# A change to a kernel

A Trainium2 kernel in raw Bass. Each change is traced through the code before it is run; then its result is given, and at the end why.

## The inputs

From the reference program:

~~~python
kernel_name = 'mk_decoder_postln_d4_seqx_r8_d5ea24'
~~~

The reference program's inputs, by name, type and shape:

~~~text
x: float32 [32, 64, 128]
ctx_1024: float32 [32, 64, 128]
mask_1x1xSxS2_bk0: bool [1, 1, 64, 64]
mask_Bx1x1xS2_ik0: int32 [32, 1, 1, 64]
mask_1x1xSxS2_ik0: int32 [1, 1, 64, 64]
L0_attn_wq: float32 [128, 128]
L0_attn_bq: float32 [128]
L0_attn_wk: float32 [128, 128]
L0_attn_bk: float32 [128]
L0_attn_wv: float32 [128, 128]
L0_attn_bv: float32 [128]
L0_attn_wo: float32 [128, 128]
L0_attn_bo: float32 [128]
L0_xattn_Wq_c: float32 [128, 128]
L0_xattn_bq_c: float32 [128]
L0_xattn_Wk_s: float32 [128, 128]
L0_xattn_bk_s: float32 [128]
L0_xattn_Wv_s: float32 [128, 128]
L0_xattn_bv_s: float32 [128]
L0_xattn_Wq_s: float32 [128, 128]
L0_xattn_bq_s: float32 [128]
L0_xattn_Wk_c: float32 [128, 128]
L0_xattn_bk_c: float32 [128]
L0_xattn_Wv_c: float32 [128, 128]
L0_xattn_bv_c: float32 [128]
L0_xattn_Wg: float32 [128, 256]
L0_xattn_bg: float32 [128]
L0_ffn_wqkv: float32 [2, 128, 1536]
L0_ffn_q_scale: float32 [2, 64]
L0_ffn_k_scale: float32 [2, 64]
L0_ffn_wo: float32 [2, 512, 128]
L0_ffn_ln_g: float32 [2, 128]
L0_ffn_ln_b: float32 [2, 128]
L0_ffn_w1: float32 [2, 128, 682]
L0_ffn_b1: float32 [2, 682]
L0_ffn_w2: float32 [2, 341, 128]
L0_ffn_b2: float32 [2, 128]
L1_attn_wq: float32 [1024, 128]
L1_attn_w_kv_down: float32 [64, 128]
L1_attn_w_k_up: float32 [1024, 64]
L1_attn_w_v_up: float32 [1024, 64]
L1_attn_wo: float32 [128, 1024]
L1_xattn_Wq: float32 [128, 128]
L1_xattn_Wk: float32 [128, 128]
L1_xattn_Wv: float32 [128, 128]
L1_xattn_Wo: float32 [128, 128]
L1_xattn_bo: float32 [128]
L1_ffn_Wr: float32 [8, 128]
L1_ffn_br: float32 [8]
L1_ffn_W1: float32 [8, 512, 128]
L1_ffn_b1: float32 [8, 512]
L1_ffn_W2: float32 [8, 128, 512]
L1_ffn_b2: float32 [8, 128]
L2_attn_Wq: float32 [128, 128]
L2_attn_bq: float32 [128]
L2_attn_Wk: float32 [128, 128]
L2_attn_bk: float32 [128]
L2_attn_Wv: float32 [128, 128]
L2_attn_bv: float32 [128]
L2_attn_Wo: float32 [128, 128]
L2_attn_bo: float32 [128]
L2_xattn_Wq: float32 [128, 128]
L2_xattn_bq: float32 [128]
L2_xattn_Wk: float32 [128, 128]
L2_xattn_bk: float32 [128]
L2_xattn_Wv: float32 [128, 128]
L2_xattn_bv: float32 [128]
L2_xattn_Wo: float32 [128, 128]
L2_xattn_bo: float32 [128]
L2_ffn_gate_w: float32 [128, 8]
L2_ffn_gate_b: float32 [8]
L2_ffn_w1: float32 [8, 128, 512]
L2_ffn_b1: float32 [8, 512]
L2_ffn_w2: float32 [8, 512, 128]
L2_ffn_b2: float32 [8, 128]
L3_attn_Wq: float32 [128, 128]
L3_attn_bq: float32 [128]
L3_attn_Wk: float32 [128, 128]
L3_attn_bk: float32 [128]
L3_attn_Wv: float32 [128, 128]
L3_attn_bv: float32 [128]
L3_attn_Wo: float32 [128, 128]
L3_attn_bo: float32 [128]
L3_attn_token_positions: int32 [256]
L3_xattn_Wq: float32 [128, 128]
L3_xattn_bq: float32 [128]
L3_xattn_Wk: float32 [128, 128]
L3_xattn_bk: float32 [128]
L3_xattn_Wv: float32 [128, 128]
L3_xattn_bv: float32 [128]
L3_ffn_kernel: bfloat16 [128, 128]
L3_ffn_input_scale: float32 [1]
L3_ffn_kernel_scale: float32 [1]
L3_ffn_bias: bfloat16 [128]
~~~

## The kernel

This version passes the check below. Parts that the changes do not touch are left out, as marked.

~~~python
from contextlib import ExitStack
import numpy as np
import concourse.bass as bass
from concourse import mybir
F32 = mybir.dt.float32
BF16 = mybir.dt.bfloat16
# ... lines 7 to 12 stand in the diff
ds = bass.ds
P = 128
B, S, D = 32, 64, 128
TILES = B * S // P
SEQS = P // S
STREAMS = (0, 1)
TURNS = TILES // 2
GROUPS = TILES // 4
GT = 512
H8, HD8 = 16, 8
HID = 341
HCH = [128, 128, 85]
EXP = 8
# ... lines 26 to 31 stand in the diff
BLOCKS = 12
(L0_ATTN, L0_CROSS, F0_ATTN, F0_GLU, F1_ATTN, F1_GLU, L1_ATTN, L1_CROSS, L1_MOE,
 L2_ATTN, L2_CROSS, L2_MOE, L3_ATTN, L3_CROSS, L3_FP8) = range(15)
PHASES = [1, 2, 6, 7, 8, 9, 10, 11, 12, 13, 14, 15][BLOCKS - 1]
# ... lines 36 to 38 left out
PREFIX = {L0_ATTN: "a0", L0_CROSS: "x0", L1_CROSS: "x1", L2_ATTN: "a2", L2_CROSS: "x2", L3_ATTN: "a3", L3_CROSS: "x3"}
# ... lines 40 to 80 left out
def program(nc, packs, dram, out):
    with ExitStack() as ctx:
        def sb(name, shape, dt=F32):
# ... lines 84 to 89 stand in the diff
        weights = {n: sb("w_" + n, [P if n == "scales" else ap.shape[0], ap.shape[1]]) for n, (ap, _) in packs.items()
                   if n not in ("moe1", "moe2", "alibi", "a2", "a3", "x3", "x1", "x2", "m2rows", "scales")}
        experts = sb("experts", [P, packs["moe1"][0].shape[1]])
        weights["moe1"] = weights["moe2"] = experts
        LATE = {"fa0": ("a2", "a3", "x3"), "fa1": ("x1", "x2"), "x0": ("m2rows",)}
        for early, late in LATE.items():
            first = 0
            for n in late:
                rows, cols = packs[n][0].shape
                weights[n] = weights[early][0:rows, first:first + cols]
                first += cols
        def part(pack, name):
            first, cols = packs[pack][1][name]
            return weights[pack][:, first:first + cols]
        ident = part("const", "ident")
        ones_row = sb("ones_row", [1, P])
# ... lines 106 to 122 left out
        def big(s, k, cols=1024):
# ... lines 124 to 150 left out
        ps = [ctx.enter_context(nc.psum_tensor(f"ps{s}", [P, 4, 512], F32)) for s in STREAMS]
        def bank(s, b, lo=0, hi=512):
            return ps[s][:, b, lo:hi]
        def pair(s, b):
            return ps[s][:, b:b + 2, :].rearrange("p a n -> p (a n)")
        signal = {n: sem(n) for n in FIRES}
        tile_done = sem("tile_done")
        setup_done = sem("setup_done")
        x_loaded, ctx_loaded, out_stored = sem("x_loaded"), sem("ctx_loaded"), sem("out_stored")
        loaded = {n: sem("loaded_" + n) for n in packs}
        masks_loaded = sem("masks_loaded")
# ... lines 162 to 173 stand in the diff
            fires = sorted(FIRES[name])
            return 16 * fires.index(ph) + s + 1 + v
        def tiles_done(ph, v, s):
# ... lines 177 to 185 left out
            def tile(self, s):
                return self.v + s
# ... lines 188 to 197 left out
        def piped3(eng, phases, body):
            body(None, None, Turn(eng, phases[0], 0))
            body(None, Turn(eng, phases[0], 0), Turn(eng, phases[0], 1))
            for n, ph in enumerate(phases):
                with eng.Fori(0, TURNS - 2) as turn:
                    body(Turn(eng, ph, turn), Turn(eng, ph, turn + 1), Turn(eng, ph, turn + 2))
                following = [Turn(eng, phases[n + 1], k) if n + 1 < len(phases) else None for k in range(2)]
                body(Turn(eng, ph, TURNS - 2), Turn(eng, ph, TURNS - 1), following[0])
                body(Turn(eng, ph, TURNS - 1), following[0], following[1])
        def mm(o, lhsT, rhs, start=True, stop=True):
            return nc.tensor.matmul(o, lhsT, rhs, start=start, stop=stop, skip_group_check=True)
# ... lines 209 to 570 left out
        def values64(s):
            return big(s, 7, VALUES64).rearrange("p (b c a d) -> p b c a d", b=SEQS, c=8, a=2)
# ... lines 573 to 623 left out
        def wide_tensor(pe):
# ... lines 625 to 646 left out
                def turn(t, s, source, done, first=0):
                    for j in range(8):
                        last = nc.tensor.transpose(pair(s, first)[:, j * P:(j + 1) * P], source[:, j * P:(j + 1) * P], ident)
                    last.then_inc(signal[done], 1)
# ... lines 651 to 762 left out
                else:
                    piped3(pe, (ph,), three)
            return run
        def wide_scalar(act):
            def run(ph):
                heads = wide_heads(ph)
                half = heads // 2
                def queries(t, first):
                    for s in STREAMS:
                        t.wait("q_turned", s)
                        nc.scalar.copy(queryT(s), pair(s, first)).then_inc(signal["qT_ready"], 1)
                def values(t, first):
                    for s in STREAMS:
                        t.wait("v_projected", s)
                        for par in range(2):
                            rows = slice(par * S, (par + 1) * S)
# ... lines 779 to 1046 left out
                def body(back, front):
                    if back:
                        gated(back)
                    if front:
                        normal(front)
                    if back:
                        finish_vector(back, lambda s: bank(s, 3, 0, P), inner if ph == F0_GLU else state,
                                      outer=ph == F1_GLU, src=inner)
# ... lines 1055 to 1072 left out
                def body(tail, middle, front):
                    if front:
                        for s in STREAMS:
                            if middle:
                                middle.wait("scores_ready", s)
                            stage_pool(front, s, state, context=True)
                    if tail:
                        for s in STREAMS:
                            norm_pool(tail, s)
# ... lines 1082 to 1159 left out
                def turned(t, s):
                    t.wait("probs_turned", s)
                    nc.scalar.copy(both_probsT(s), bank(s, 2, P, 2 * P)).then_inc(signal["probsT_ready"], 1)
# ... lines 1163 to 1268 left out
        def carver():
            used = [0]
            def carve(cols, rows=P, dt=F32):
                words = cols if dt == F32 else -(-cols // (2 if dt == BF16 else 4))
                used[0] += words
                assert used[0] <= 2 * SCRATCH
                view = arena[0:rows, used[0] - words:used[0]]
                return view if dt == F32 else view.bitcast(dt)
            return carve
        def group_of(x, g):
            return x[:, ds(g * 4, 4), :].rearrange("p a n -> p (a n)")
        carve = carver()
# ... lines 1281 to 1290 stand in the diff
            nc.gpsimd.tensor_copy(g_x, group_of(state, g)).then_inc(gs["g_staged"], 1)
        def group_norm_pool(pool, use, g):
            pool.wait_ge(gs["g_var"], 4 * use + 1 + g)
            nc.gpsimd.tensor_tensor(g_rstd, g_var, minus_half[:, 0:4], ALU.pow).then_inc(gs["g_rstd"], 1)
        def group_norm_vector(dve, use, g):
            for tt in range(4):
                last = nc.vector.bn_stats(g_stats[:, 6 * tt:6 * tt + 6], g_acc[:, tt * D:(tt + 1) * D])
            last.then_inc(gs["g_stats"], 1)
# ... lines 1299 to 1311 left out
        def group_turn(pe, use, g):
            pe.wait_ge(gs["g_staged"], 4 * use + 1 + g)
            for tt in range(4):
                last = nc.tensor.transpose(bank(1, 2, tt * P, (tt + 1) * P), g_x[:, tt * D:(tt + 1) * D], ident)
            last.then_inc(gs["g_turned"], 1)
        def group_logits(pe, use, g, pack, bias):
            pe.wait_ge(gs["g_xT"], 4 * use + 1 + g)
            for tt in range(4):
                o = bank(1, 3, tt * EXP, (tt + 1) * EXP)
                mm(o, g_xT[:, tt * P:(tt + 1) * P], part(pack, "wr"), stop=False)
                last = mm(o, ones_row[:, :], part("rows", bias), start=False)
            last.then_inc(gs["g_logits"], 1)
        def group_turn_scalar(act, use, g):
            act.wait_ge(gs["g_turned"], 4 * use + 1 + g)
            nc.scalar.copy(g_xT, bank(1, 2)).then_inc(gs["g_xT"], 1)
        def groups(eng, body):
# ... lines 1328 to 1450 stand in the diff
        logits_all, probs_all, rank_all, onehot_all, weighted_all, count_all = (carve(NT8) for _ in range(6))
        top_all, sum_all, inv_all, best_all, first_all, slot_all = (carve(TILES) for _ in range(6))
        onehot16, upto16, ones16 = carve(NT8, dt=BF16), carve(P, dt=BF16), carve(P, dt=BF16)
        zero512 = carve(512)
        at_slot = [carve(CAP) for _ in STREAMS]
# ... lines 1456 to 1460 left out
        cm = gate_sems
        def moe2_pool(ph):
            pool = pool_engine
# ... lines 1464 to 1470 stand in the diff
                for s in STREAMS:
                    pool.wait_ge(cm["c_dispatched"], turn * 2 + s + 1)
                    nc.gpsimd.tensor_copy(xs[s][:, :], state[:, ds(turn * 2 + s, 1), :].rearrange("p a n -> p (a n)"))\
                        .then_inc(cm["c_staged"], 1)
            pool.wait_ge(cm["c_dispatched"], 2 + TILES)
            def body(back, front):
                if back:
                    for s in STREAMS:
                        norm_pool(back, s)
            piped(pool, ph, body)
        def moe2_tensor(ph):
            pe = tensor_engine
            pe.wait_ge(loaded["moe2"], 16)
            pe.wait_ge(loaded["m2rows"], 16)
# ... lines 1485 to 1492 stand in the diff
            for t in range(TILES - 1):
                last = mm(count[:, (t + 1) * EXP:], ones16, onehot16[:, t * EXP:(t + 1) * EXP].unsqueeze(1)
# ... lines 1495 to 1507 left out
            def up(e):
                if e >= 2:
                    pe.wait_ge(cm["c_gelu"], e - 1)
                for f in range(FCH):
                    last = mm(bank(0, 2 + e % 2, f * CAP, (f + 1) * CAP),
                              part("moe2", "w1")[:, (e * FCH + f) * P:(e * FCH + f + 1) * P],
                              slotsT[:, e * CAP:(e + 1) * CAP])
                last.then_inc(cm["c_up"], 1)
# ... lines 1516 to 1543 left out
            piped(pe, ph, body)
        def moe2_scalar(ph):
# ... lines 1546 to 1552 stand in the diff
            nc.scalar.copy(slotsT.rearrange("p (a n) -> p a n", a=2), ps[0][:, 0:2, 0:320]).then_inc(cm["c_slotsT"], 1)
            for e in range(EXP):
# ... lines 1555 to 1557 left out
                for f in range(FCH):
                    last = nc.scalar.activation(hidden80[e % 2][:, f * CAP:(f + 1) * CAP],
                                                bank(0, 2 + e % 2, f * CAP, (f + 1) * CAP), ACT.Gelu_apprx_tanh,
                                                bias=part("moe2", "b1")[:, e * FCH + f:e * FCH + f + 1])
# ... lines 1562 to 1564 left out
            def body(back, front):
                if front:
                    for s in STREAMS:
                        front.wait("dispatch_turned", s)
                        nc.scalar.copy(dispatchT[s], pair(s, 2)[0:CAP, :]).then_inc(signal["dispatchT_ready"], 1)
            piped(act, ph, body)
        def moe2_vector(ph):
            dve = vector_engine
            steps = [0]
            def then(ins):
                steps[0] += 1
                ins.then_inc(cm["c_chain"], 1)
                dve.wait_ge(cm["c_chain"], steps[0])
            def tiled(x):
                return x.rearrange("p (t e) -> p t e", t=TILES)
# ... lines 1580 to 1586 stand in the diff
                return nc.vector.tensor_tensor(
                    dispatch[s].rearrange("p (e c) -> p e c", e=EXP),
# ... lines 1589 to 1595 stand in the diff
            nc.vector.memset(zero512, 0.0)
            nc.vector.memset(ones16, 1.0)
            nc.vector.tensor_copy(upto16, part("const", "upto"))
# ... lines 1599 to 1607 left out
            then(nc.vector.tensor_tensor(tiled(rank_all), tiled(rank_all), part("const", "falling").unsqueeze(1)
                                         .broadcast_to([P, TILES, EXP]), ALU.mult))
# ... lines 1610 to 1622 left out
            def body(back, front):
                if front:
                    for s in STREAMS:
                        if back:
                            back.wait("dispatch_turned", s)
                        make_dispatch(front.tile(s), s, front.v + TILES + s + 1, weighted_all)\
                            .then_inc(signal["dispatched_made"], 1)
                if back:
                    finish_vector(back, lambda s: bank(s, 0, 0, D), state)
            piped(dve, ph, body)
        carve = carver()
# ... lines 1634 to 1668 left out
        def fp8_vector(ph):
# ... lines 1670 to 1699 left out
                def then(ins, alone=False):
                    steps[0] += 1
                    assert steps[0] <= per_group
                    ins.then_inc(fs[name], 1)
                    dve.wait_ge(fs[name], g * per_group + steps[0])
                    if alone:
                        dve.nop(nofuse=True)
# ... lines 1707 to 1712 left out
            def body(g, following):
# ... lines 1714 to 1718 left out
                then = chain("f_back", g, back_steps)
# ... lines 1720 to 1730 left out
        def _(sp):
# ... lines 1732 to 1734 left out
            sp.dma_start(weights["rows"][:, :], packs["rows"][0]).then_inc(loaded["rows"], 16)
            sp.dma_start(weights["scales"][:, :], packs["scales"][0][0].partition_broadcast(P))\
                .then_inc(loaded["scales"], 16)
            sp.dma_start(own_u8[:, :], dram["own"].unsqueeze(0).broadcast_to([SEQS, S, S])).then_inc(masks_loaded, 16)
            sp.dma_start(mask_int[:, :], dram["seq"].unsqueeze(0).broadcast_to([SEQS, S, S])).then_inc(masks_loaded, 16)
            for b in range(SEQS):
                sp.dma_start(pads_int[b * S:(b + 1) * S, :, :], dram["pads"][:, b, :].partition_broadcast(S))\
                    .then_inc(masks_loaded, 16)
            sp.dma_start(ctxT[:, :, :], dram["ctxT"].rearrange("d (t p) -> d t p", p=P)).then_inc(ctx_loaded, 16)
            for n in ("x0", "fa0", "fg0", "fa1", "fg1", "a1", "moe1"):
                sp.dma_start(weights[n][:, :], packs[n][0]).then_inc(loaded[n], 16)
            for early, done in (("x0", L0_CROSS), ("fa0", F0_ATTN), ("fa1", F1_ATTN)):
                if PHASES > done + 1:
                    sp.wait_ge(tile_done, 2 + 16 * (done + 1))
                    for n in LATE[early]:
                        sp.dma_start(weights[n], packs[n][0]).then_inc(loaded[n], 16)
                        sp.wait_ge(loaded[n], 16)
            if PHASES > F1_GLU + 1:
# ... lines 1753 to 1758 stand in the diff
                sp.wait_ge(loaded["moe2"], 16)
            if PHASES > L3_CROSS + 1:
                sp.wait_ge(tile_done, 2 + 16 * (L3_CROSS + 1))
                sp.dma_start(w16, dram["kernel8"]).then_inc(loaded8, 16)
                sp.dma_start(bias8, dram["bias8"][0].partition_broadcast(P)).then_inc(loaded8, 16)
                sp.dma_start(scale8, dram["scales8"][0].partition_broadcast(P)).then_inc(loaded8, 16)
            sp.wait_ge(tile_done, 2 + 16 * PHASES)
            sp.dma_start(out.rearrange("(t p) d -> p t d", p=P), state[:, :, :]).then_inc(out_stored, 16)
            sp.wait_ge(out_stored, 16)
        @block.gpsimd
        def _(pool):
# ... lines 1770 to 1776 left out
        def _(pe):
# ... lines 1778 to 1783 left out
                        "moe2": moe2_tensor, "fp8": fp8_tensor})
        @block.scalar
        def _(act):
# ... lines 1787 to 1804 left out
                nc.vector.tensor_tensor(rope_f[l][:, :], part("const", "rope_xpos"),
                                        weights["scales"][:, l * 256:(l + 1) * 256], ALU.mult)
# ... lines 1807 to 1809 left out
            nc.vector.tensor_copy(causal16[:, :], part("const", "causal")).then_inc(setup_done, 1)
# ... lines 1811 to 1848 left out
    for _ in range(3):
# ... lines 1850 to 1854 left out
    return np.concatenate(parts, axis=1)
def constants():
    p = np.arange(P)
    causal = np.where(np.arange(S)[None, :] <= (p % S)[:, None], 0.0, NEG).astype(np.float32)
    own_head = (((p // HD8) % 8)[:, None] == np.arange(8)[None, :]).astype(np.float32)
# ... lines 1860 to 1866 stand in the diff
def chunked(w):
    n = w.shape[0] // P
# ... lines 1869 to 1873 left out
def layout(i):
    swap = np.arange(D) ^ 1
    def narrow(wq, wk, wv, wo=None, bq=None, bk=None, bv=None, rope=False):
# ... lines 1877 to 1879 left out
        if bq is not None:
            out["bv"] = bv[:, None]
            rows = [bq, bk]
# ... lines 1883 to 1889 left out
    packs = {"const": constants()}
# ... lines 1891 to 1907 left out
    for l in range(2):
# ... lines 1909 to 1911 left out
        b1 = i["L0_ffn_b1"][l]
        w2 = rows_to(i["L0_ffn_w2"][l], 3 * P)
        packs[f"fg{l}"] = {"w1": i["L0_ffn_w1"][l], "w2": chunked(w2),
                           "b1": np.concatenate([rows_to(b1[:HID], 3 * P).reshape(3, P),
                                                 rows_to(b1[HID:], 3 * P).reshape(3, P)]).T,
                           "ln": np.stack([i["L0_ffn_ln_g"][l], i["L0_ffn_ln_b"][l]], axis=1)}
    packs["a1"] = {"wqk": i["L1_attn_wq"].T, "down": i["L1_attn_w_kv_down"].T,
# ... lines 1919 to 1927 stand in the diff
    packs["moe2"] = {"w1": i["L2_ffn_w1"].transpose(1, 0, 2).reshape(D, EXP * FF),
                     "w2": i["L2_ffn_w2"].reshape(EXP, FCH, P, D).transpose(2, 0, 1, 3).reshape(P, EXP * FCH * D),
# ... lines 1930 to 1936 left out
def kernel(**inputs):
# ... lines 1938 to 1941 left out
    arrays, dram, packs = {}, {}, {}
    def declare(name, a):
        a = np.ascontiguousarray(a)
        arrays["in_" + name] = a
        return nc.dram_tensor("in_" + name, a.shape, mybir.dt.from_np(a.dtype), kind="ExternalInput").ap()
    for name, parts in layout(i).items():
        where, first = {}, 0
        for part, a in parts.items():
            where[part] = (first, a.shape[1])
            first += a.shape[1]
        whole = np.concatenate(list(parts.values()), axis=1)
        if name == "alibi":
            whole = whole.astype(i["L3_ffn_kernel"].dtype)
        packs[name] = (declare("pack_" + name, whole), where)
# ... lines 1956 to 1967 left out
~~~

## The check

Each version is built for the chip and then run in the instruction-level simulator with its race detector on. The run must end, and the outputs must be finite and agree with the reference within bounds. A version can fail by a data race, a semaphore race, a deadlock, NaN or inf, wrong values, a read of memory that it has not written, or a refusal by the build. The simulator fills memory that was never written with NaN and refuses most reads of bytes that still belong to an earlier tile. The race detector takes semaphore waits and drains, with what follows from them, as order. Queue order serves between TensorE's matmuls and transposes, except in the row-tile case below; on another engine it does not order a compute instruction's write after an earlier compute instruction's read, whatever the distance. It also counts as data races, when nothing orders them, two engines on one PSUM bank and 32-partition quadrant, reads included; two matmuls from different row tiles of one tiling mode into one bank and quadrant; and two Pool instructions in which different Q7 cores both read or both write the same 16 partitions, the cores being counted from each operand's start partition. A wait on an engine's compute instruction covers its earlier compute instructions. Most reads of SBUF or PSUM bytes last written under another tensor's name are refused, padding included.

## Change 1, to the kernel above

~~~diff
--- before.py
+++ after.py
@@ -7,6 +7,7 @@
 FP8 = mybir.dt.float8e4
 U8 = mybir.dt.uint8
 I32 = mybir.dt.int32
+U32 = mybir.dt.uint32
 ALU = mybir.AluOpType
 ACT = mybir.ActivationFunctionType
 X_AXIS = mybir.AxisListType.X
@@ -26,6 +27,9 @@
 FF = 512
 FCH = FF // P
 CAP = 80
+SORTED = TILES + EXP - 1
+SORT_GROUPS = -(-SORTED // 4)
+EXPERT_COLS = FF + FCH * D + FCH
 EPS = 1e-5
 NEG = -1e30
 OFF = -1e20
@@ -84,6 +88,8 @@
             return ctx.enter_context(nc.sbuf_tensor(name, shape, dt))
         def sem(name):
             return ctx.enter_context(nc.semaphore(name))
+        moe_in = nc.dram_tensor("moe_in", (TILES * P, D), F32).ap()
+        moe_out = nc.dram_tensor("moe_out", (SORTED * P, D), F32).ap()
         state = sb("state", [P, TILES, D])
         inner = sb("inner", [P, TILES, D])
         ctxT = sb("ctxT", [P, TILES, P])
@@ -162,12 +168,15 @@
         bias_made, bias_kept, values_blank = sem("bias_made"), sem("bias_kept"), sem("values_blank")
         tables_ready = sem("tables_ready")
         moe_sems = {n: sem(n) for n in (
-            "g_staged", "g_turned", "g_xT", "g_logits", "g_top", "g_eq", "g_rank", "g_first", "g_onehot",
-            "g_oneturned", "g_onehotT", "g_bias", "h_done", "relu_done", "ye_done", "acc_done",
-            "g_sum", "g_stats", "g_mean", "g_var", "g_rstd")}
+            "g_staged", "g_turned", "g_xT", "g_logits", "g_sum", "g_stats", "g_mean", "g_var", "g_rstd")}
         gate_sems = {n: sem(n) for n in (
             "c_logits", "c_chain", "c_shifted", "c_exp", "c_onehot", "c_counts", "c_staged", "c_made", "c_slot",
             "c_dispatched", "c_slotsT", "c_up", "c_gelu", "c_down", "c_out")}
+        sort_sems = {n: sem(n) for n in (
+            "m_turned", "m_turned_copy", "m_counted", "m_chain", "m_chosen", "m_x_stored", "m_up", "m_relu", "m_down",
+            "m_fetched", "m_copied", "m_placed")}
+        stored = [sem(f"stored{k}") for k in range(3)]
+        rows_moved = [sem(f"rows_moved{j}") for j in range(SORT_GROUPS)]
         fp_sems = {n: sem(n) for n in ("f_once", "f_chain", "f_back", "f_rounded", "f_turned", "f_turned_copy", "f_y")}
         loaded8 = sem("loaded8")
         def at(name, ph, v, s):
@@ -1281,10 +1290,6 @@
         g_x, g_xT, g_acc = carve(GT), carve(GT), carve(GT)
         NORM = 24 + 8 + 4 + 4
         g_stats, g_moments, g_var, g_rstd = carve(24), carve(8), carve(4), carve(4)
-        g_hidden = [carve(GT) for _ in range(2 * FCH)]
-        g_onehotT = carve(GT, rows=EXP)
-        g_eq, g_onehot = carve(4 * EXP), carve(4 * EXP)
-        g_max, g_first = carve(4), carve(4)
         gs = moe_sems
         def group_stage_pool(pool, ph, use, g):
             pool.wait_ge(tile_done, 2 + 16 * ph + g * 4)
@@ -1328,123 +1333,283 @@
             with eng.Fori(0, GROUPS - 1) as g:
                 body(g, g + 1)
             body(GROUPS - 1, None)
+        carve = carver()
+        carve(3 * GT + NORM)
+        m_acc = carve(TILES * D)
+        m_xT = m_gathered = carve(TILES * P)
+        m_sorted = carve(SORT_GROUPS * GT)
+        m_out = [carve(GT) for _ in range(3)]
+        m_weights = [carve(EXPERT_COLS) for _ in range(3)]
+        m_sortedT = [g_x, g_xT]
+        m_hidden_all = carve(3 * GT)
+        m_hidden = [m_hidden_all[:, k * GT:(k + 1) * GT] for k in range(3)]
+        m_onehotT = carve(TILES * P, rows=EXP)
+        m_eq, m_onehot, m_count = carve(TILES * EXP), carve(TILES * EXP), carve(TILES * EXP)
+        m_max, m_first, m_slot = carve(TILES), carve(TILES), carve(TILES)
+        m_slot32 = carve(TILES).bitcast(U32)
+        m_full, m_tiles, m_end, m_before = carve(EXP), carve(EXP), carve(EXP), carve(EXP)
+        m_over, m_upto8, m_ends = carve(EXP * TILES), carve(EXP * EXP), carve(EXP * EXP)
+        m_past = carve(SORTED * EXP)
+        m_expert = carve(SORTED)
+        m_expert32 = carve(SORTED).bitcast(I32)
+        m_onehot16, m_upto16, m_ones16 = carve(TILES * EXP, dt=BF16), carve(P, dt=BF16), carve(P, dt=BF16)
+        m_token = carve(SORTED)
+        m_token32 = carve(SORTED).bitcast(U32)
+        m_starts = carve(SORTED + 1)
+        m_quotient, m_remainder = carve(TILES), carve(TILES)
+        m_from, m_in_tile = m_out[0][:, 0:TILES * (SORTED + 1)], m_out[1][:, 0:TILES * SORTED]
+        m_place16 = m_out[2].bitcast(BF16)[:, 0:TILES * 2 * SORTED]
+        m_row16 = m_hidden_all.bitcast(BF16)[:, 0:TILES * P]
+        ms = sort_sems
+        X_TURNED, ONE_TURNED, ROWS_TURNED = 0, GROUPS, 2 * GROUPS
+        LOGITS, COUNTS, FOUND, BIASES = 1, 2, 3, 3
+        ONEHOT, PLACES, TOKENS, SUMMED = 1, 2, 3, 3
+        LAST_TILES = SORTED - 4 * (SORT_GROUPS - 1)
+        def tiles_in(j):
+            return 4 if j + 1 < SORT_GROUPS else LAST_TILES
+        def sorted_rows(x, j):
+            return x[j * GT:j * GT + tiles_in(j) * P, :].rearrange("(t p) d -> p t d", p=P)
+        def by_tile(x, j):
+            return x[:, 0:tiles_in(j) * P].rearrange("p (t d) -> p t d", d=D)
+        def moe1_sync(sp):
+            sp.wait_ge(tile_done, 2 + 16 * L1_MOE)
+            sp.dma_start(moe_in.rearrange("(t p) d -> p t d", p=P), state[:, :, :]).then_inc(ms["m_x_stored"], 16)
+            for j in range(SORT_GROUPS):
+                sp.wait_ge(ms["m_copied"], j + 1)
+                sp.dma_start(sorted_rows(moe_out, j), by_tile(m_out[j % 3], j)).then_inc(stored[j % 3], 16)
         def moe1_pool(ph):
             pool = pool_engine
-            group_stage_pool(pool, ph, 0, 0)
-            def body(g, following):
-                if following is not None:
-                    pool.wait_ge(gs["g_sum"], 1 + g)
-                    pool.nop(nofuse=True)
-                    nc.gpsimd.tensor_copy(g_x, group_of(state, following)).then_inc(gs["g_staged"], 1)
-                group_norm_pool(pool, 0, g)
-            groups(pool, body)
+            pool.wait_ge(ms["m_x_stored"], 16)
+            pool.wait_ge(ms["m_chosen"], TOKENS)
+            for i in range(SORTED):
+                nc.gpsimd.indirect_dma_start(m_sorted[:, i * P:(i + 1) * P], None, moe_in,
+                                             bass.IndirectOffsetOnAxis(m_token32[:, i:i + 1], 0))                    .then_inc(rows_moved[i // 4], 16)
+            for k in range(3):
+                pool.wait_ge(stored[k], 16 * SORT_GROUPS // 3)
+            for g in range(GROUPS + 1):
+                if g < GROUPS:
+                    for t in range(4 * g, 4 * g + 4):
+                        nc.gpsimd.indirect_dma_start(m_gathered[:, t * D:(t + 1) * D], None, moe_out,
+                                                     bass.IndirectOffsetOnAxis(m_slot32[:, t:t + 1], 0))\
+                            .then_inc(rows_moved[g], 16)
+                if g:
+                    group_norm_pool(pool, 0, g - 1)
         def moe1_tensor(ph):
             pe = tensor_engine
             pe.wait_ge(loaded["moe1"], 16)
-            def up(g, e):
+            pe.wait_ge(tile_done, 2 + 16 * ph)
+            hidden_bank = [(0, 1), (0, 2), (0, 3)]
+            turned_bank = [(1, 1), (1, 2)]
+            out_bank = [(0, 0), (1, 0)]
+            onehot_bank = [(0, 1), (0, 2), (0, 3), (1, 0)]
+            for q in range(GROUPS):
+                for k in range(4):
+                    last = nc.tensor.transpose(bank(0, q, k * P, (k + 1) * P), state[:, 4 * q + k, :], ident)
+                last.then_inc(ms["m_turned"], 1)
+            mm(bank(1, 3, 0, TILES * EXP), ones_row[:, :],
+               part("rows", "m1_br").unsqueeze(1).broadcast_to([1, TILES, EXP]), stop=False)
+            for q in range(GROUPS):
+                pe.wait_ge(ms["m_turned_copy"], X_TURNED + q + 1)
+                for t in range(4 * q, 4 * q + 4):
+                    last = mm(bank(1, 3, t * EXP, (t + 1) * EXP), m_xT[:, t * P:(t + 1) * P], part("moe1", "wr"),
+                              start=False)
+            last.then_inc(ms["m_counted"], 1)
+            pe.wait_ge(ms["m_chosen"], ONEHOT)
+            count = bank(0, 0, 0, (TILES + 1) * EXP)
+            for t in range(TILES):
+                last = mm(count[:, (t + 1) * EXP:], m_ones16, m_onehot16[:, t * EXP:(t + 1) * EXP]
+                          .unsqueeze(1).broadcast_to([P, TILES - t, EXP]), start=(t == 0), stop=False)
+                if t == 0:
+                    mm(count[:, 0:TILES * EXP], m_upto16, m_onehot16, start=False, stop=False)
+            last.then_inc(ms["m_counted"], 1)
+            pe.wait_ge(ms["m_chosen"], PLACES)
+            for q in range(GROUPS):
+                pe.wait_ge(ms["m_placed"], q + 1)
+                for t in range(4 * q, 4 * q + 4):
+                    last = mm(bank(1, 3, 0, 2 * SORTED), m_row16[:, t * P:(t + 1) * P],
+                              m_place16[:, t * 2 * SORTED:(t + 1) * 2 * SORTED],
+                              start=(t == 0), stop=(t == TILES - 1))
+            last.then_inc(ms["m_counted"], 1)
+            for q in range(GROUPS):
+                s, b = onehot_bank[q]
+                for k in range(4):
+                    t = 4 * q + k
+                    last = nc.tensor.transpose(ps[s][0:EXP, b, k * P:(k + 1) * P],
+                                               m_onehot[:, t * EXP:(t + 1) * EXP], ident)
+                last.then_inc(ms["m_turned"], 1)
+            for q in range(GROUPS):
+                s, b = onehot_bank[q]
+                pe.wait_ge(ms["m_turned_copy"], ONE_TURNED + q + 1)
+                for k in range(4):
+                    t = 4 * q + k
+                    last = mm(bank(s, b, k * D, (k + 1) * D), m_onehotT[:, t * P:(t + 1) * P],
+                              part("moe1", "b2")[0:EXP, :])
+                last.then_inc(ms["m_counted"], 1)
+            def turn(j):
+                s, b = turned_bank[j % 2]
+                pe.wait_ge(rows_moved[j], 16 * tiles_in(j))
+                for k in range(tiles_in(j)):
+                    last = nc.tensor.transpose(bank(s, b, k * P, (k + 1) * P),
+                                               m_sorted[:, j * GT + k * P:j * GT + (k + 1) * P], ident)
+                last.then_inc(ms["m_turned"], 1)
+            def up(i):
+                s, b = hidden_bank[i % 3]
+                if i % 4 == 0:
+                    pe.wait_ge(ms["m_turned_copy"], ROWS_TURNED + i // 4 + 1)
+                pe.wait_ge(ms["m_fetched"], i + 1)
+                if i >= 3:
+                    pe.wait_ge(ms["m_relu"], i - 2)
                 for f in range(FCH):
-                    if e:
-                        pe.wait_ge(gs["relu_done"], g * 32 + 4 * (e - 1) + f + 1)
-                    mm(bank(0, f), part("moe1", "w1")[:, (e * FCH + f) * P:(e * FCH + f + 1) * P], g_xT)\
-                        .then_inc(gs["h_done"], 1)
-            def down(g, e):
-                pe.wait_ge(gs["relu_done"], g * 32 + 4 * e + 4)
-                if e >= 2:
-                    pe.wait_ge(gs["acc_done"], g * 8 + e - 1)
-                for tt in range(4):
-                    for f in range(FCH):
-                        last = mm(bank(1, e % 2, tt * D, (tt + 1) * D),
-                                  g_hidden[(e % 2) * FCH + f][:, tt * P:(tt + 1) * P],
-                                  part("moe1", "w2")[:, (e * FCH + f) * D:(e * FCH + f + 1) * D],
-                                  start=(f == 0), stop=(f == FCH - 1))
-                last.then_inc(gs["ye_done"], 1)
-            def body(g, following):
-                pe.wait_ge(gs["g_onehot"], 1 + g)
-                for tt in range(4):
-                    last = nc.tensor.transpose(ps[1][0:EXP, 3, tt * P:(tt + 1) * P],
-                                               g_onehot[:, tt * EXP:(tt + 1) * EXP], ident)
-                last.then_inc(gs["g_oneturned"], 1)
-                up(g, 0)
-                pe.wait_ge(gs["g_onehotT"], 1 + g)
-                for tt in range(4):
-                    last = mm(bank(1, 3, tt * D, (tt + 1) * D), g_onehotT[:, tt * P:(tt + 1) * P],
-                              part("moe1", "b2")[0:EXP, :])
-                last.then_inc(gs["g_bias"], 1)
-                for e in range(EXP):
-                    if e + 1 < EXP:
-                        up(g, e + 1)
-                    if following is not None and e == EXP - 2:
-                        group_turn(pe, 0, following)
-                    if following is not None and e == EXP - 1:
-                        group_logits(pe, 0, following, "moe1", "m1_br")
-                    down(g, e)
-            group_turn(pe, 0, 0)
-            group_logits(pe, 0, 0, "moe1", "m1_br")
-            groups(pe, body)
+                    last = mm(bank(s, b, f * P, (f + 1) * P), m_weights[i % 3][:, f * P:(f + 1) * P],
+                              m_sortedT[i // 4 % 2][:, i % 4 * P:(i % 4 + 1) * P])
+                last.then_inc(ms["m_up"], 1)
+            def down(i):
+                s, b = out_bank[i // 4 % 2]
+                pe.wait_ge(ms["m_relu"], i + 1)
+                if i % 4 == 0 and i >= 8:
+                    pe.wait_ge(ms["m_copied"], i // 4 - 1)
+                for f in range(FCH):
+                    last = mm(bank(s, b, i % 4 * D, (i % 4 + 1) * D), m_hidden[i % 3][:, f * P:(f + 1) * P],
+                              m_weights[i % 3][:, FF + f * D:FF + (f + 1) * D], start=(f == 0), stop=(f == FCH - 1))
+                last.then_inc(ms["m_down"], 1)
+            pe.wait_ge(ms["m_chosen"], SUMMED + GROUPS)
+            turn(0)
+            for i in range(SORTED + 1):
+                if i < SORTED:
+                    up(i)
+                if i % 4 == 1 and i // 4 + 1 < SORT_GROUPS:
+                    turn(i // 4 + 1)
+                if i:
+                    down(i - 1)
         def moe1_scalar(ph):
             act = scalar_engine
-            act.wait_ge(loaded["moe1"], 16)
-            def body(g, following):
-                act.wait_ge(gs["g_oneturned"], 1 + g)
-                nc.scalar.copy(g_onehotT, ps[1][0:EXP, 3, :]).then_inc(gs["g_onehotT"], 1)
-                for e in range(EXP):
-                    if e >= 2:
-                        act.wait_ge(gs["ye_done"], g * 8 + e - 1)
-                    for f in range(FCH):
-                        act.wait_ge(gs["h_done"], g * 32 + 4 * e + f + 1)
-                        nc.scalar.activation(g_hidden[(e % 2) * FCH + f], bank(0, f), ACT.Relu,
-                                             bias=part("moe1", "b1")[:, e * FCH + f:e * FCH + f + 1])\
-                            .then_inc(gs["relu_done"], 1)
-                if following is not None:
-                    group_turn_scalar(act, 0, following)
-            group_turn_scalar(act, 0, 0)
-            groups(act, body)
+            for q in range(GROUPS):
+                act.wait_ge(ms["m_turned"], X_TURNED + q + 1)
+                nc.scalar.copy(m_xT[:, q * GT:(q + 1) * GT], bank(0, q)).then_inc(ms["m_turned_copy"], 1)
+            for q, (s, b) in enumerate([(0, 1), (0, 2), (0, 3), (1, 0)]):
+                act.wait_ge(ms["m_turned"], ONE_TURNED + q + 1)
+                nc.scalar.copy(m_onehotT[:, q * GT:(q + 1) * GT], ps[s][0:EXP, b, :]).then_inc(ms["m_turned_copy"], 1)
+            def turned(j):
+                act.wait_ge(ms["m_turned"], ROWS_TURNED + j + 1)
+                n = tiles_in(j) * P
+                nc.scalar.copy(m_sortedT[j % 2][:, 0:n], bank(1, 1 + j % 2, 0, n)).then_inc(ms["m_turned_copy"], 1)
+            turned(0)
+            for i in range(SORTED):
+                act.wait_ge(ms["m_up"], i + 1)
+                if i >= 3:
+                    act.wait_ge(ms["m_down"], i - 2)
+                for f in range(FCH):
+                    last = nc.scalar.activation(m_hidden[i % 3][:, f * P:(f + 1) * P],
+                                                bank(0, 1 + i % 3, f * P, (f + 1) * P), ACT.Relu,
+                                                bias=m_weights[i % 3][:, FF + GT + f:FF + GT + f + 1])
+                last.then_inc(ms["m_relu"], 1)
+                if i % 4 == 1 and i // 4 + 1 < SORT_GROUPS:
+                    turned(i // 4 + 1)
         def moe1_vector(ph):
             dve = vector_engine
-            def four(x):
-                return x.rearrange("p (t e) -> p t e", t=4)
-            def wide4(x):
-                return x.unsqueeze(2).broadcast_to([P, 4, EXP])
-            def first_best(g):
-                dve.wait_ge(gs["g_logits"], 1 + g)
-                logits = four(bank(1, 3, 0, 4 * EXP))
-                nc.vector.reduce_max(g_max, logits, X_AXIS).then_inc(gs["g_top"], 1)
-                dve.wait_ge(gs["g_top"], 1 + g)
-                nc.vector.tensor_tensor(four(g_eq), logits, wide4(g_max), ALU.is_equal).then_inc(gs["g_eq"], 1)
-                dve.wait_ge(gs["g_eq"], 1 + g)
-                nc.vector.tensor_tensor(four(g_eq), four(g_eq), part("const", "falling").unsqueeze(1)
-                                        .broadcast_to([P, 4, EXP]), ALU.mult).then_inc(gs["g_rank"], 1)
-                dve.wait_ge(gs["g_rank"], 1 + g)
-                nc.vector.reduce_max(g_first, four(g_eq), X_AXIS).then_inc(gs["g_first"], 1)
-            def indicators(g):
-                dve.wait_ge(gs["g_first"], 1 + g)
-                nc.vector.tensor_tensor(four(g_onehot), four(g_eq), wide4(g_first), ALU.is_equal)\
-                    .then_inc(gs["g_onehot"], 1)
-            def body(g, following):
+            steps = [0]
+            def then(ins):
+                steps[0] += 1
+                ins.then_inc(ms["m_chain"], 1)
+                dve.wait_ge(ms["m_chain"], steps[0])
+            def tiled(x):
+                return x.rearrange("p (t e) -> p t e", t=TILES)
+            def per_tile(x):
+                return x.unsqueeze(2).broadcast_to([P, TILES, EXP])
+            iota8 = part("const", "slot")[:, 0:EXP]
+            falling = part("const", "falling").unsqueeze(1).broadcast_to([P, TILES, EXP])
+            dve.wait_ge(tile_done, 2 + 16 * ph)
+            nc.vector.memset(m_ones16, 1.0)
+            nc.vector.tensor_copy(m_upto16, part("const", "upto"))
+            nc.vector.tensor_scalar(m_starts, part("const", "slot")[:, 0:SORTED + 1], float(P), None, ALU.mult)
+            then(nc.vector.tensor_tensor(m_upto8.rearrange("p (e f) -> p e f", e=EXP),
+                                         iota8.unsqueeze(2).broadcast_to([P, EXP, EXP]),
+                                         iota8.unsqueeze(1).broadcast_to([P, EXP, EXP]), ALU.is_ge))
+            dve.wait_ge(ms["m_counted"], LOGITS)
+            logits = tiled(bank(1, 3, 0, TILES * EXP))
+            then(nc.vector.reduce_max(m_max, logits, X_AXIS))
+            then(nc.vector.tensor_tensor(tiled(m_eq), logits, per_tile(m_max), ALU.is_equal))
+            then(nc.vector.tensor_tensor(tiled(m_eq), tiled(m_eq), falling, ALU.mult))
+            then(nc.vector.reduce_max(m_first, tiled(m_eq), X_AXIS))
+            then(nc.vector.tensor_tensor(tiled(m_onehot), tiled(m_eq), per_tile(m_first), ALU.is_equal))
+            nc.vector.tensor_copy(m_onehot16, m_onehot).then_inc(ms["m_chosen"], 1)
+            dve.wait_ge(ms["m_counted"], COUNTS)
+            then(nc.vector.tensor_scalar(m_full, bank(0, 0, TILES * EXP, (TILES + 1) * EXP), 1.0 / P, None, ALU.mult))
+            over = m_over.rearrange("p (e k) -> p e k", e=EXP)
+            then(nc.vector.tensor_tensor(over, m_full.unsqueeze(2).broadcast_to([P, EXP, TILES]),
+                                         part("const", "slot")[:, 0:TILES].unsqueeze(1)
+                                         .broadcast_to([P, EXP, TILES]), ALU.is_gt))
+            then(nc.vector.reduce_sum(m_tiles, over, X_AXIS))
+            ends = m_ends.rearrange("p (e f) -> p e f", e=EXP)
+            then(nc.vector.tensor_tensor(ends, m_upto8.rearrange("p (e f) -> p e f", e=EXP),
+                                         m_tiles.unsqueeze(1).broadcast_to([P, EXP, EXP]), ALU.mult))
+            then(nc.vector.reduce_sum(m_end, ends, X_AXIS))
+            then(nc.vector.tensor_tensor(m_before, m_end, m_tiles, ALU.subtract))
+            then(nc.vector.tensor_scalar(m_before, m_before, float(P), -1.0, ALU.mult, ALU.add))
+            then(nc.vector.tensor_tensor(tiled(m_count), tiled(bank(0, 0, 0, TILES * EXP)),
+                                         m_before.unsqueeze(1).broadcast_to([P, TILES, EXP]), ALU.add))
+            then(nc.vector.tensor_tensor(m_count, m_count, m_onehot, ALU.mult))
+            then(nc.vector.reduce_sum(m_slot, tiled(m_count), X_AXIS))
+            nc.vector.tensor_copy(m_slot32, m_slot)
+            from_tile = m_from.rearrange("p (t i) -> p t i", t=TILES)
+            place = m_place16.rearrange("p (t a i) -> p t a i", t=TILES, a=2)
+            then(nc.vector.tensor_tensor(from_tile, m_slot.unsqueeze(2).broadcast_to([P, TILES, SORTED + 1]),
+                                         m_starts.unsqueeze(1).broadcast_to([P, TILES, SORTED + 1]), ALU.is_ge))
+            nc.vector.reduce_sum(m_quotient, from_tile[:, :, 1:], X_AXIS)
+            then(nc.vector.tensor_tensor(m_in_tile.rearrange("p (t i) -> p t i", t=TILES), from_tile[:, :, 0:SORTED],
+                                         from_tile[:, :, 1:], ALU.subtract))
+            nc.vector.tensor_tensor(place[:, :, 0, :], m_in_tile.rearrange("p (t i) -> p t i", t=TILES),
+                                    part("const", "slot")[:, 0:TILES].unsqueeze(2).broadcast_to([P, TILES, SORTED]),
+                                    ALU.mult)
+            nc.vector.tensor_scalar(place[:, :, 1, :], m_in_tile.rearrange("p (t i) -> p t i", t=TILES),
+                                    part("const", "row"), None, ALU.mult).then_inc(ms["m_chosen"], 1)
+            then(nc.vector.scalar_tensor_tensor(out=m_remainder, in0=m_quotient, scalar=-float(P), in1=m_slot,
+                                                op0=ALU.mult, op1=ALU.add))
+            for q in range(GROUPS):
+                nc.vector.tensor_tensor(
+                    m_row16[:, q * GT:(q + 1) * GT].rearrange("p (t r) -> p t r", t=4),
+                    part("const", "slot").unsqueeze(1).broadcast_to([P, 4, P]),
+                    m_remainder[:, 4 * q:4 * q + 4].unsqueeze(2).broadcast_to([P, 4, P]), ALU.is_equal)                    .then_inc(ms["m_placed"], 1)
+            dve.wait_ge(ms["m_counted"], FOUND)
+            then(nc.vector.tensor_copy(m_token, bank(1, 3, SORTED, 2 * SORTED)))
+            nc.vector.scalar_tensor_tensor(out=m_token32, in0=bank(1, 3, 0, SORTED), scalar=float(P), in1=m_token,
+                                           op0=ALU.mult, op1=ALU.add).then_inc(ms["m_chosen"], 1)
+            past = m_past.rearrange("p (i e) -> p i e", e=EXP)
+            tile_no = part("const", "slot")[:, 0:SORTED].unsqueeze(2).broadcast_to([P, SORTED, EXP])
+            then(nc.vector.tensor_tensor(past, tile_no, m_end.unsqueeze(1).broadcast_to([P, SORTED, EXP]), ALU.is_ge))
+            then(nc.vector.reduce_sum(m_expert, past, X_AXIS))
+            then(nc.vector.tensor_scalar(m_expert, m_expert, float(EXP - 1), None, ALU.min))
+            then(nc.vector.tensor_scalar(m_expert32, m_expert, float(EXPERT_COLS), None, ALU.mult))
+            def fetch(i):
+                first = dve.value_load(m_expert32[0:1, i:i + 1], min_val=0, max_val=(EXP - 1) * EXPERT_COLS)
+                if i >= 3:
+                    dve.wait_ge(ms["m_down"], i - 2)
+                nc.vector.tensor_copy(m_weights[i % 3], part("moe1", "experts")[:, ds(first, EXPERT_COLS)])                    .then_inc(ms["m_fetched"], 1)
+            def copy_out(j):
+                n = tiles_in(j) * P
+                dve.wait_ge(ms["m_down"], min(4 * j + 4, SORTED))
+                if j >= 3:
+                    dve.wait_ge(stored[j % 3], 16)
+                nc.vector.tensor_copy(m_out[j % 3][:, 0:n], bank(j % 2, 0, 0, n)).then_inc(ms["m_copied"], 1)
+            for i in range(3):
+                fetch(i)
+            for q, (s, b) in enumerate([(0, 1), (0, 2), (0, 3), (1, 0)]):
+                dve.wait_ge(ms["m_counted"], BIASES + q + 1)
+                nc.vector.tensor_tensor(m_acc[:, q * GT:(q + 1) * GT],
+                                        state[:, 4 * q:4 * q + 4, :].rearrange("p a n -> p (a n)"),
+                                        bank(s, b), ALU.add).then_inc(ms["m_chosen"], 1)
+            for i in range(3, SORTED):
+                fetch(i)
+                if i >= 6 and (i - 6) % 4 == 0:
+                    copy_out((i - 6) // 4)
+            copy_out(SORT_GROUPS - 1)
+            for g in range(GROUPS):
                 dve.wait_ge(tile_done, 2 + 16 * ph + 4 * g)
-                dve.wait_ge(gs["g_bias"], 1 + g)
-                nc.vector.tensor_tensor(g_acc, g_x, bank(1, 3), ALU.add).then_inc(gs["g_sum"], 1)
-                dve.wait_ge(gs["g_sum"], 1 + g)
-                for e in range(EXP):
-                    if following is not None and e == EXP - 1:
-                        first_best(following)
-                    dve.wait_ge(gs["ye_done"], g * 8 + e + 1)
-                    if e:
-                        dve.wait_ge(gs["acc_done"], g * 8 + e)
-                    for tt in range(4):
-                        cols = slice(tt * D, (tt + 1) * D)
-                        last = nc.vector.scalar_tensor_tensor(
-                            out=g_acc[:, cols], in0=bank(1, e % 2)[:, cols],
-                            scalar=g_onehot[:, tt * EXP + e:tt * EXP + e + 1], in1=g_acc[:, cols],
-                            op0=ALU.mult, op1=ALU.add)
-                    last.then_inc(gs["acc_done"], 1)
-                dve.wait_ge(gs["acc_done"], g * 8 + EXP)
-                if following is not None:
-                    indicators(following)
+                dve.wait_ge(rows_moved[g], 2 * 4 * 16)
+                nc.vector.tensor_tensor(g_acc, m_acc[:, g * GT:(g + 1) * GT], m_gathered[:, g * GT:(g + 1) * GT],
+                                        ALU.add).then_inc(gs["g_sum"], 1)
+                dve.wait_ge(gs["g_sum"], g + 1)
                 group_norm_vector(dve, 0, g)
-            first_best(0)
-            indicators(0)
-            groups(dve, body)
         carve = carver()
         carve(2 * GT)
         NT8 = TILES * EXP
@@ -1464,7 +1629,7 @@
             for g in range(GROUPS):
                 if g:
                     pool.wait_ge(cm["c_logits"], g)
-                group_stage_pool(pool, ph, 1, 0) if g == 0 else \
+                group_stage_pool(pool, ph, 0, 0) if g == 0 else \
                     nc.gpsimd.tensor_copy(g_x, state[:, 4 * g:4 * g + 4, :].rearrange("p a n -> p (a n)"))\
                     .then_inc(gs["g_staged"], 1)
             with pool.Fori(0, TURNS) as turn:
@@ -1485,8 +1650,8 @@
             for g in range(GROUPS):
                 if g:
                     pe.wait_ge(cm["c_logits"], g)
-                group_turn(pe, 1, g)
-                group_logits(pe, 1, g, "moe2", "m2_bg")
+                group_turn(pe, 0, g)
+                group_logits(pe, 0, g, "moe2", "m2_bg")
             pe.wait_ge(cm["c_onehot"], 1)
             count = bank(0, 2, 0, NT8)
             mm(count, upto16, onehot16, stop=False)
@@ -1546,7 +1711,7 @@
             act = scalar_engine
             act.wait_ge(loaded["moe2"], 16)
             for g in range(GROUPS):
-                group_turn_scalar(act, 1, g)
+                group_turn_scalar(act, 0, g)
             act.wait_ge(cm["c_shifted"], 1)
             nc.scalar.activation(probs_all, probs_all, ACT.Exp).then_inc(cm["c_exp"], 1)
             act.wait_ge(cm["c_dispatched"], 2 + TILES)
@@ -1580,7 +1745,7 @@
             def spread(x):
                 return x.unsqueeze(2).broadcast_to([P, TILES, EXP])
             def make_dispatch(tile, s, count, chosen):
-                nc.vector.tensor_tensor(at_slot[s], part("const", "slot"),
+                nc.vector.tensor_tensor(at_slot[s], part("const", "slot")[:, 0:CAP],
                                         slot_all[:, ds(tile, 1)].broadcast_to([P, CAP]), ALU.is_equal)\
                     .then_inc(cm["c_slot"], 1)
                 dve.wait_ge(cm["c_slot"], count)
@@ -1589,7 +1754,7 @@
                     chosen[:, ds(tile * EXP, EXP)].unsqueeze(2).broadcast_to([P, EXP, CAP]),
                     at_slot[s].unsqueeze(1).broadcast_to([P, EXP, CAP]), ALU.mult)
             for g in range(GROUPS):
-                dve.wait_ge(gs["g_logits"], 4 + g + 1)
+                dve.wait_ge(gs["g_logits"], g + 1)
                 nc.vector.tensor_copy(logits_all[:, g * 4 * EXP:(g + 1) * 4 * EXP], bank(1, 3, 0, 4 * EXP))\
                     .then_inc(cm["c_logits"], 1)
             dve.wait_ge(cm["c_logits"], GROUPS)
@@ -1753,6 +1918,8 @@
                 sp.wait_ge(tile_done, 2 + 16 * (F1_GLU + 1))
                 sp.dma_start(alibi16.rearrange("p n k -> p (n k)"), packs["alibi"][0]).then_inc(loaded["alibi"], 16)
                 sp.wait_ge(loaded["alibi"], 16)
+            if PHASES > L1_MOE:
+                moe1_sync(sp)
             if PHASES > L1_MOE + 1:
                 sp.wait_ge(tile_done, 2 + 16 * (L1_MOE + 1))
                 sp.dma_start(experts[:, :], packs["moe2"][0]).then_inc(loaded["moe2"], 16)
@@ -1860,7 +2027,7 @@
     return {"ident": np.eye(P, dtype=np.float32), "causal": causal, "own_head": own_head, "rope8": rope8_table(),
             "rope64": rope64_table(False), "rope_xpos": rope64_table(True),
             "falling": np.tile(np.arange(EXP, 0, -1, dtype=np.float32), (P, 1)),
-            "slot": np.tile(np.arange(CAP, dtype=np.float32), (P, 1)),
+            "slot": np.tile(np.arange(P, dtype=np.float32), (P, 1)), "row": p[:, None].astype(np.float32),
             "upto": (p[:, None] <= p[None, :]).astype(np.float32)}
 def by_parity(w, heads, d):
     return w.reshape(w.shape[0], heads // 2, 2, d).transpose(0, 2, 1, 3).reshape(w.shape[0], heads * d)
@@ -1919,9 +2086,11 @@
                    "k_up": rows_to(i["L1_attn_w_k_up"].T, P), "wv": rows_to(by_parity(by_parity(i["L1_attn_w_v_up"].T, 16, 64), 16, 64), P),
                    "wo": chunked(by_parity(i["L1_attn_wo"], 16, 64).T)}
     packs["x1"] = narrow(*named("L1_xattn_", "Wq Wk Wv Wo"))
-    packs["moe1"] = {"w1": i["L1_ffn_W1"].transpose(2, 0, 1).reshape(D, EXP * FF),
-                     "w2": i["L1_ffn_W2"].reshape(EXP, D, FCH, P).transpose(3, 0, 2, 1).reshape(P, EXP * FCH * D),
-                     "b1": i["L1_ffn_b1"].reshape(EXP * FCH, P).T, "wr": i["L1_ffn_Wr"].T,
+    packs["moe1"] = {"experts": np.concatenate([i["L1_ffn_W1"].transpose(2, 0, 1),
+                                                i["L1_ffn_W2"].reshape(EXP, D, FCH, P).transpose(3, 0, 2, 1)
+                                                .reshape(P, EXP, FCH * D),
+                                                i["L1_ffn_b1"].reshape(EXP, FCH, P).transpose(2, 0, 1)], axis=2)
+                     .reshape(P, EXP * EXPERT_COLS), "wr": i["L1_ffn_Wr"].T,
                      "b2": rows_to(i["L1_ffn_b2"], P)}
     packs["a2"] = narrow(*named("L2_attn_", "Wq Wk Wv Wo bq bk bv"))
     packs["x2"] = narrow(*named("L2_xattn_", "Wq Wk Wv Wo bq bk bv"))
~~~

### Trace

1. Hunks in order.
 - Constants: SORTED = 16+8-1 = 23, SORT_GROUPS = 6, EXPERT_COLS = 512+512+4 = 1028, and U32.
 - Two DRAM tensors, moe_in (2048 rows) and moe_out (2944 rows).
 - Semaphores: old g_* ones removed; sort_sems, stored[3] and rows_moved[6] added.
 - Arena: g_hidden and related views removed, m_* views added.
 - moe1_* rewritten for Pool, PE, ACT, DVE and SP.
 - moe2: `use` goes from 1 to 0, and its g_logits wait from `4 + g + 1` to `g + 1`.
 - "slot" grows from 80 to 128 columns, "row" is added, and the moe1 pack is regrouped by expert.

2. Space. The carve sums in words: 1576 + 2048 + 2048 + 3072 + 1536 + 3084 + 1536 + 2048 = 16948. Small views add 384+48+16+32+256+184+46+192+46+24+32 = 1260, giving 18208. The bound `2 * SCRATCH` is left out. `big(s, 7, VALUES64)` with b=2, c=8, a=2 suggests a large arena, but d is not printed. The sum cannot be compared.

3. Aliases. m_from needs 16*24 = 384 of 512 words. m_in_tile needs 368. m_place16 needs 736 of 1024 bf16. m_row16 needs 2048 of 3072 bf16. All fit and stay in one arena tensor. Are they overwritten too early? PE reads m_place16 and m_row16 before its third m_counted. DVE waits FOUND = 3 before any copy_out. ACT writes m_hidden only after m_up, which follows those matmuls on PE. m_xT is reused as m_gathered only after the stores, long after the logits. Closed.

4. Logits. PE waits loaded["moe1"] and tile_done, then transposes into banks (0,0..3). ACT copies each after m_turned q+1. The bias matmul opens bank (1,3) with start over columns 0..127, and the per-tile matmuls accumulate with start=False. All bits are set by the bias write, so the sums are right. PE waits for all four copies before ending the logits, so the later count in bank (0,0) cannot meet ACT's read.

5. Counts. t=0 with start=True covers columns 8..135. The upto16 matmul with start=False overwrites columns 0..7, whose bits were cleared for the bank, and adds on 8..127. At t=15 the column start is 128 and the width 8. Columns 128..135 hold the totals. The zero-region rule of the Trainium skill's PSUM page supports this.

6. Slots. m_full = n/128, and counting k in 0..15 below it gives the ceiling. The ceilings sum to at most 23. m_end is the inclusive prefix. m_before = (end-tiles)*128 - 1, and adding the inclusive rank gives a zero-based slot up to 2943. Each same-engine dependence is covered by `then`. reduce_sum into m_quotient carries no increment, but the following `then` on m_in_tile covers it before m_remainder reads it.

7. Inverse. place holds the tile number and row, each at most 127, exact in bf16. row16 is one-hot in slot mod 128. Products over t start at t=0 in bank (1,3). DVE finished reading the logits there before m_chosen = 2, which PE waits. Columns 0..22 give the tile and 23..45 the row. The token is 128*tile + row, and empty slots give 0, a valid row. The stt has one PSUM input and one SBUF input, which is allowed.

8. Are m_chosen values consistent? onehot16 gives 1, place 2, token32 3, sums 4..7. PE waits `SUMMED + GROUPS` = 7. m_counted runs 1, 2, 3, then 4..7. m_turned and m_turned_copy run 4, 8, then rows to 14. All agree.

9. Gathers. moe_in is stored after tile_done; Pool waits m_x_stored 16 and TOKENS. rows_moved[j] totals 64, or 48 for j=5. The Trainium skill's DMA page warns about several DMAs sharing a semaphore, but PE waits for the full total of those issued: `16 * tiles_in(j)`. The second batch on rows_moved[0..3] is issued only after all stored counts reach 32 = 2*16, which follow copy_out, m_down and PE's first wait. DVE then waits 128. No ambiguous wait.

10. Expert loop, first trips. fetch(0..2) need no wait. DVE does not wait loaded["moe1"] itself; its LOGITS wait follows PE's own load wait. up(0) needs m_turned_copy 9 and fetched 1. i=1: up(1), turn(1), down(0) waits relu 1. up(3) waits relu 1 before bank (0,1) is reused. ACT for i=3 waits m_down 1 before m_hidden[0] is rewritten. fetch(3) waits m_down 1, and down(0) itself followed relu 1, so ACT's bias read is ordered too.

11. Middle trips. turn(2) at i=5 writes bank (1,1); up(0) had waited ACT's copy out of it. ACT then writes m_sortedT[0] after m_turned 11, issued after up(3). DVE's fetch(6) waits m_down 4, and copy_out(0) waits the same 4. down(8) waits m_copied 1; PE first issues up(9), which needs fetch(9), while copy_out(0) lies between fetch(6) and fetch(7). No cycle. copy_out(3) waits stored[0] 16; the second store there follows copy_out(3).

12. Last trips. i=22: up(22), down(21), fetch(22), then copy_out(4) waits m_down 20. i=23: down(22). copy_out(5) waits min(24,23) = 23 and copies 384 columns; the store covers rows 2560..2943. Every moe_out row is written before the gathers.

13. Banks in the loop. Hidden uses (0,1..3), turned (1,1..2), output (0,0) and (1,0). Bias sums used (0,1..3) and (1,0), read by DVE before m_chosen 7. Within an output bank each tile's group finishes before the next start, and start clears bits, not data. Closed.

14. Registers and operands. value_load reads m_expert32 after a waited write; max 7*1028 = 7196, plus 1028 = 8224, the width of "experts". Twenty-three loaded values live on DVE; the builder's register handling is not printed. Weight layout: W1 as [D,E,FF], W2 as [P,E,(f d)], b1 at 1024+f, matching the slices. Total width stays 8224 + 8 + 128, so the shared tensor with moe2 keeps its shape.

15. Tail. m_acc holds state plus the selected b2; PE's wait on 7 and DVE's later m_down waits order its re-read. g_acc is rewritten only after tile_done 4g. Pool issues gather g, then norm g-1, and DVE needs only rows_moved[g-1] before that, so no cycle. g_var counts run 1..4 under use 0.

16. moe2. moe1 no longer increments g_staged, g_turned, g_xT or g_logits, so use 0 gives 1..4 at each wait. make_dispatch slices slot to CAP. The g_x rewrite follows tile_done, after all moe1 reads.

17. Weighing. No fault emerges. The riskiest accesses are the second gathers into m_xT's bytes and the reuse of rows_moved, closed by `pool.wait_ge(stored[k], 16 * SORT_GROUPS // 3)`. The unseen arena bound and register supply remain. Forecast: the version passes.

Verdict before the run: it passes the check (chance of passing: 77 in 100).

### Result

The version passed the check. It also gave the right result on a Trainium2 chip.

## Why change 1 passed

A near version failed with a data race:

~~~text
RaceCondition: Single-core race (core 0)
WRITE(moe_in) without proper synchronization with prior op WRITE(moe_in) that updates m_scattered to 16, but this WRITE only waited on m_scattered >= 0. Both are SDMA packets (numbered per (queue, engine) ring, over the whole run, in the order their producers registered them): prior is packet #0 on SWDGE queue 0 (qPoolDynamic) engine 15; current is packets on SWDGE queue 0 (qPoolDynamic) engines 0,1,2,3,4,5,6,7 (#1 on engine 0): one is a single packet on engine 15 and the other is sprayed over several engines, of which that one is not known to move, alone, the bytes both touch, so no ring posi [cut]
[cut]
~~~

From that version to this one (the hunks that bear on the fault; 12 others are left out):

~~~diff
--- before.py
+++ after.py
@@ -1368,7 +1373,6 @@
             return x[:, 0:tiles_in(j) * P].rearrange("p (t d) -> p t d", d=D)
         def moe1_sync(sp):
-            sp.wait_ge(ms["m_scattered"], 16 * TILES)
-            for j in range(SORT_GROUPS):
-                sp.dma_start(by_tile(m_sorted[:, j * GT:], j), sorted_rows(moe_in, j)).then_inc(rows_moved[j], 16)
+            sp.wait_ge(tile_done, 2 + 16 * L1_MOE)
+            sp.dma_start(moe_in.rearrange("(t p) d -> p t d", p=P), state[:, :, :]).then_inc(ms["m_x_stored"], 16)
             for j in range(SORT_GROUPS):
                 sp.wait_ge(ms["m_copied"], j + 1)
@@ -1376,9 +1380,9 @@
         def moe1_pool(ph):
             pool = pool_engine
-            pool.wait_ge(moe_blank, 32)
-            pool.wait_ge(ms["m_chosen"], SLOTS)
-            for t in range(TILES):
-                nc.gpsimd.indirect_dma_start(moe_in, bass.IndirectOffsetOnAxis(m_slot32[:, t:t + 1], 0),
-                                             state[:, t, :], None).then_inc(ms["m_scattered"], 16)
+            pool.wait_ge(ms["m_x_stored"], 16)
+            pool.wait_ge(ms["m_chosen"], TOKENS)
+            for i in range(SORTED):
+                nc.gpsimd.indirect_dma_start(m_sorted[:, i * P:(i + 1) * P], None, moe_in,
+                                             bass.IndirectOffsetOnAxis(m_token32[:, i:i + 1], 0))                    .then_inc(rows_moved[i // 4], 16)
             for k in range(3):
                 pool.wait_ge(stored[k], 16 * SORT_GROUPS // 3)
@@ -1539,5 +1551,28 @@
             then(nc.vector.tensor_tensor(m_count, m_count, m_onehot, ALU.mult))
             then(nc.vector.reduce_sum(m_slot, tiled(m_count), X_AXIS))
-            nc.vector.tensor_copy(m_slot32, m_slot).then_inc(ms["m_chosen"], 1)
+            nc.vector.tensor_copy(m_slot32, m_slot)
+            from_tile = m_from.rearrange("p (t i) -> p t i", t=TILES)
+            place = m_place16.rearrange("p (t a i) -> p t a i", t=TILES, a=2)
+            then(nc.vector.tensor_tensor(from_tile, m_slot.unsqueeze(2).broadcast_to([P, TILES, SORTED + 1]),
+                                         m_starts.unsqueeze(1).broadcast_to([P, TILES, SORTED + 1]), ALU.is_ge))
+            nc.vector.reduce_sum(m_quotient, from_tile[:, :, 1:], X_AXIS)
+            then(nc.vector.tensor_tensor(m_in_tile.rearrange("p (t i) -> p t i", t=TILES), from_tile[:, :, 0:SORTED],
+                                         from_tile[:, :, 1:], ALU.subtract))
+            nc.vector.tensor_tensor(place[:, :, 0, :], m_in_tile.rearrange("p (t i) -> p t i", t=TILES),
+                                    part("const", "slot")[:, 0:TILES].unsqueeze(2).broadcast_to([P, TILES, SORTED]),
+                                    ALU.mult)
+            nc.vector.tensor_scalar(place[:, :, 1, :], m_in_tile.rearrange("p (t i) -> p t i", t=TILES),
+                                    part("const", "row"), None, ALU.mult).then_inc(ms["m_chosen"], 1)
+            then(nc.vector.scalar_tensor_tensor(out=m_remainder, in0=m_quotient, scalar=-float(P), in1=m_slot,
+                                                op0=ALU.mult, op1=ALU.add))
+            for q in range(GROUPS):
+                nc.vector.tensor_tensor(
+                    m_row16[:, q * GT:(q + 1) * GT].rearrange("p (t r) -> p t r", t=4),
+                    part("const", "slot").unsqueeze(1).broadcast_to([P, 4, P]),
+                    m_remainder[:, 4 * q:4 * q + 4].unsqueeze(2).broadcast_to([P, 4, P]), ALU.is_equal)                    .then_inc(ms["m_placed"], 1)
+            dve.wait_ge(ms["m_counted"], FOUND)
+            then(nc.vector.tensor_copy(m_token, bank(1, 3, SORTED, 2 * SORTED)))
+            nc.vector.scalar_tensor_tensor(out=m_token32, in0=bank(1, 3, 0, SORTED), scalar=float(P), in1=m_token,
+                                           op0=ALU.mult, op1=ALU.add).then_inc(ms["m_chosen"], 1)
             past = m_past.rearrange("p (i e) -> p i e", e=EXP)
             tile_no = part("const", "slot")[:, 0:SORTED].unsqueeze(2).broadcast_to([P, SORTED, EXP])
~~~

The easiest place to break was the token shuffle through `moe_in`, whose rows are chosen at run time. The near version issued sixteen indirect writes from `state[:, t, :]` into `moe_in`, each with `.then_inc(ms["m_scattered"], 16)` and no wait between them. The message names a write of `moe_in` that takes m_scattered to 16 and a later write that waited only on `m_scattered >= 0`: likely the scatter for t=0 and a later one, on different engines of the Pool queue.

The slots are meant to be distinct, so the rows should not meet. The checker found bytes that both writes touch and no order between them. The Trainium skill agrees about the order: nothing orders DMAs across the 16 engines except a completion-semaphore wait.

The passing version inverts the permutation into `m_token32`. SP writes `moe_in` once, in a plain store that raises `m_x_stored`. Pool waits `pool.wait_ge(ms["m_x_stored"], 16)` and then only reads `moe_in`, through gathers whose destinations `m_sorted[:, i * P:(i + 1) * P]` are fixed and disjoint. The rule comes from the message and the skill's DMA page. Whether the near version's scatters would spoil data on a chip: not run.

The trace in hindsight. The forecast was right. Step 9 traced the order around `moe_in`: one store into `moe_in`, a full wait, then gathers, with `rows_moved` waited at 64 (48 for the last group) and later at 128. Step 17 ranks the second gathers and the reuse of `rows_moved` as riskiest; the near version's run shows that the first shuffle, how `moe_in` is filled, was the place where the race was reported. Steps 2 and 14 left the arena bound and the register supply open because their lines are not printed; the pass settles both for the build.

To carry over. When rows are permuted through DRAM by several indirect DMAs, check whether the run-time index is on the write side: unordered scatters into one tensor race where their rows meet, while one waited store followed by gathers into fixed, disjoint tiles leaves only reads.
